# A change to a kernel

A Trainium2 kernel in raw Bass. Each change is traced through the code before it is run; then its result is given, and at the end why.

## The inputs

From the reference program:

~~~python
kernel_name = 'mk_xattn_ffn_d1_seqx_r4_8e6f6d'
~~~

The reference program's inputs, by name, type and shape:

~~~text
x: float32 [2, 1024, 256]
ctx_1024: float32 [2, 77, 256]
L0_xattn_W: float32 [256, 256]
L0_xattn_b: float32 [256]
L0_ffn_wf: float32 [256, 256]
L0_ffn_uf: float32 [256, 256]
L0_ffn_bf: float32 [256]
L0_ffn_wi: float32 [256, 256]
L0_ffn_ui: float32 [256, 256]
L0_ffn_bi: float32 [256]
L0_ffn_wc: float32 [256, 256]
L0_ffn_uc: float32 [256, 256]
L0_ffn_bc: float32 [256]
L0_ffn_wo: float32 [256, 256]
L0_ffn_uo: float32 [256, 256]
L0_ffn_bo: float32 [256]
L0_ffn_in_c: float32 [256]
~~~

## The kernel

This version passes the check below.

~~~python
from contextlib import ExitStack
import concourse.bass as bass
from concourse import mybir
F32 = mybir.dt.float32
F32R = mybir.dt.float32r
ALU = mybir.AluOpType
ACT = mybir.ActivationFunctionType
AX = mybir.AxisListType
P = 128
STEPS, ROWS, D = 2, 1024, 256
KEYS = 77
KC = D // P
GROUPS = 2
SLAB = ROWS // GROUPS
TILES = SLAB // P
SLABS = GROUPS * STEPS
EPS = 1e-5
GATES = 3
HEAD = 3
RING = 4
CW_COLS = D + STEPS * KEYS
V_GATE, V_ATTN, V_C0, V_COUNT = 0, GATES * KC, GATES * KC + KC, GATES * KC + 2 * KC
def build(nc, x, xT, vec_cw, wT, uT, bo, out):
    with ExitStack() as ctx:
        def sb(name, shape, dt=F32):
            return ctx.enter_context(nc.sbuf_tensor(name, shape, dt))
        def psum(name):
            return ctx.enter_context(nc.psum_tensor(name, [P, 512], F32))
        def sem(name):
            return ctx.enter_context(nc.semaphore(name))
        X = sb("X", [P, SLABS, TILES, D])
        XT = sb("XT", [P, 2, KC, SLAB])
        vec_CW = sb("vec_CW", [P, V_COUNT + KC * CW_COLS])
        vec = vec_CW[:, 0:V_COUNT]
        CW = vec_CW[:, V_COUNT:].rearrange("p (k c) -> p k c", k=KC)
        W = sb("W", [P, KC, HEAD + 1, D])
        U = sb("U", [P, KC, HEAD + 1, D])
        W_hi = sb("W_hi", [P, KC, HEAD + 1, D], F32R)
        W_lo = sb("W_lo", [P, KC, HEAD + 1, D], F32R)
        U_hi = sb("U_hi", [P, KC, HEAD + 1, D], F32R)
        U_lo = sb("U_lo", [P, KC, HEAD + 1, D], F32R)
        bo_all = sb("bo_all", [P, D])
        ident = sb("ident", [P, P])
        mean_w = sb("mean_w", [P, P])
        neg_half = sb("neg_half", [P, TILES])
        T_T = sb("T_T", [P, KC, STEPS * KEYS])
        Tc_T = sb("Tc_T", [P, KC, STEPS * KEYS])
        w_stats = sb("w_stats", [P, KC, 6])
        w_mean = sb("w_mean", [P, KC, 2])
        W_c = sb("W_c", [P, KC, D])
        b_c = sb("b_c", [P, KC])
        T_rows = sb("T_rows", [KEYS, STEPS, D])
        bias0 = sb("bias0", [P, GATES * KC])
        bias1 = sb("bias1", [P, GATES * KC])
        bias_u = sb("bias_u", [P, GATES * KC])
        st1 = sb("st1", [P, SLABS, TILES, 6])
        mv1 = sb("mv1", [P, SLABS, TILES, 2])
        ve1 = sb("ve1", [P, SLABS, TILES])
        rstd1 = sb("rstd1", [P, SLABS, TILES])
        st2 = sb("st2", [P, SLABS, TILES, 6])
        mv2 = sb("mv2", [P, SLABS, TILES, 2])
        ve2 = sb("ve2", [P, SLABS, TILES])
        rstd2 = sb("rstd2", [P, SLABS, TILES])
        row_max = sb("row_max", [P, SLABS, TILES])
        exp_bias = sb("exp_bias", [P, SLABS, TILES])
        row_sum = sb("row_sum", [P, SLABS, TILES])
        row_rec = sb("row_rec", [P, SLABS, TILES])
        probs = sb("probs", [P, SLABS, TILES, KEYS])
        probs_n = sb("probs_n", [P, SLABS, TILES, KEYS])
        probs_T = sb("probs_T", [KEYS, 2, SLAB])
        H = sb("H", [P, 2, TILES, D])
        HT_hi = sb("HT_hi", [P, SLABS, KC, SLAB], F32R)
        HT_lo = sb("HT_lo", [P, SLABS, KC, SLAB], F32R)
        gate = sb("gate", [P, GATES, KC, SLAB])
        keep = sb("keep", [P, KC, SLAB])
        add = sb("add", [P, KC, SLAB])
        C = sb("C", [P, 2, KC, SLAB])
        C_hi = sb("C_hi", [P, 2, KC, SLAB], F32R)
        C_lo = sb("C_lo", [P, 2, KC, SLAB], F32R)
        head = sb("head", [P, TILES, STEPS, D])
        warm = sb("warm", [P, 1])
        p_scores = psum("p_scores")
        p_probsT = psum("p_probsT")
        p_slab = [psum(f"p_slab{k}") for k in range(2)]
        p_ring = [psum(f"p_ring{k}") for k in range(RING)]
        p_head_c = [p_scores, p_probsT, *p_slab]
        p_t = (p_slab[1], p_ring[2])
        p_tc = (p_probsT, p_slab[0])
        p_bmean = p_ring[1]
        def p_score(s, a):
            return p_ring[0] if s == 1 else p_ring[3] if a == 2 else p_scores
        def p_turn(s, a):
            return p_ring[2] if (s, a) == (0, 2) else p_probsT
        def p_att(s):
            return (p_ring[3], p_ring[2]) if s == 1 else p_slab
        def p_hT(s, a):
            return p_ring[1:3] if (s, a) == (0, 2) else p_slab
        def parts(s):
            return ((0, 2), (2, TILES)) if s == 0 else ((0, TILES),)
        def quarters(s, a, k):
            return KC * (a // 2) + k + 1 if s == 0 else 2 * KC * s + 2 * (k + 1)
        l_bo, l_w, l_u, l_wo, l_uo = (sem(n) for n in ("l_bo", "l_w", "l_u", "l_wo", "l_uo"))
        l_cw = [sem(f"l_cw{k}") for k in range(KC)]
        l_x = {(s, a): sem(f"l_x{s}_{a}") for s in range(SLABS) for a, _ in parts(s)}
        l_xT = {(s, a): sem(f"l_xT{s}_{a}") for s in range(SLABS) for a, _ in parts(s)}
        stored = [sem(f"stored{j}") for j in range(TILES)]
        s_warm = sem("s_warm")
        s_zero = sem("s_zero")
        s_ident = sem("s_ident")
        s_half = sem("s_half")
        s_mean = sem("s_mean")
        s_whi = sem("s_whi")
        s_wlo = sem("s_wlo")
        s_head_hi = sem("s_head_hi")
        s_head_lo = sem("s_head_lo")
        s_uhi = sem("s_uhi")
        s_ulo = sem("s_ulo")
        s_wst = sem("s_wst")
        s_wmean = sem("s_wmean")
        s_bmean = sem("s_bmean")
        s_bc = sem("s_bc")
        s_tps = sem("s_tps")
        s_tT = sem("s_tT")
        s_wc = sem("s_wc")
        s_tcps = sem("s_tcps")
        s_trows = sem("s_trows")
        s_tc = sem("s_tc")
        s_trc = sem("s_trc")
        s_bps = sem("s_bps")
        s_bu = sem("s_bu")
        s_bias = sem("s_bias")
        s_st1, s_mv1, s_ve1, s_rstd1 = (sem(n) for n in ("s_st1", "s_mv1", "s_ve1", "s_rstd1"))
        s_scores = sem("s_scores")
        s_max = sem("s_max")
        s_ebias = sem("s_ebias")
        s_exp = sem("s_exp")
        s_rec = sem("s_rec")
        s_pn = sem("s_pn")
        s_pT = sem("s_pT")
        s_pTc = sem("s_pTc")
        s_att = sem("s_att")
        s_x1 = sem("s_x1")
        s_st2, s_mv2, s_ve2, s_rstd2 = (sem(n) for n in ("s_st2", "s_mv2", "s_ve2", "s_rstd2"))
        s_h = sem("s_h")
        s_hT = sem("s_hT")
        s_hhi = sem("s_hhi")
        s_hlo = sem("s_hlo")
        s_ring = sem("s_ring")
        s_act = sem("s_act")
        s_keep = sem("s_keep")
        s_add = sem("s_add")
        s_c = sem("s_c")
        s_chi = sem("s_chi")
        s_clo = sem("s_clo")
        s_hc = sem("s_hc")
        s_hb = sem("s_hb")
        s_pre = sem("s_pre")
        s_tanh = sem("s_tanh")
        s_y = [sem("s_y_pool"), sem("s_y_dve")]
        first = {("gates", 0, 0): 0, ("gates", 0, 1): 6, ("gates", 1, 0): 12, ("head", 0): 18,
                 ("gates", 1, 1): 22, ("head", 1): 28}
        def taken(n):
            return n + 1 - TILES * sum(first["head", g] < n for g in range(GROUPS))
        def gate_of(i):
            return i // GATES, i % GATES
        block = ctx.enter_context(nc.Block())
        @block.sync
        def _(sp):
            n = V_COUNT + CW_COLS
            sp.dma_start(vec_CW[:, 0:n], vec_cw[:, 0:n]).then_inc(l_cw[0], 16)
            sp.dma_start(vec_CW[:, n:], vec_cw[:, n:]).then_inc(l_cw[1], 16)
            def load_slab(s):
                if s >= 2:
                    sp.wait_ge(s_scores, TILES * (s - 1))
                for a, b in parts(s):
                    g, t = s // STEPS, s % STEPS
                    rows = x[t, g * SLAB:(g + 1) * SLAB, :].rearrange("(p j) d -> p j d", j=TILES)
                    sp.dma_start(X[:, s, a:b], rows[:, a:b]).then_inc(l_x[s, a], 16)
                    sp.dma_start(XT[:, s % 2, :, a * P:b * P], xT[:, s, :, a * P:b * P]).then_inc(l_xT[s, a], 16)
            load_slab(0)
            sp.dma_start(W[:, :, 0:GATES], wT[:, :, 0:GATES]).then_inc(l_w, 16)
            load_slab(1)
            sp.dma_start(U[:, :, 0:GATES], uT[:, :, 0:GATES]).then_inc(l_u, 16)
            load_slab(2)
            sp.dma_start(U[:, :, HEAD], uT[:, :, HEAD]).then_inc(l_uo, 16)
            sp.dma_start(W[:, :, HEAD], wT[:, :, HEAD]).then_inc(l_wo, 16)
            sp.dma_start(bo_all[:], bo.to_broadcast([P, D])).then_inc(l_bo, 16)
            load_slab(3)
            for g in range(GROUPS):
                for j in range(TILES):
                    sp.wait_ge(s_y[j % 2], g * TILES // 2 + j // 2 + 1)
                    rows = out[:, g * SLAB:(g + 1) * SLAB, :].rearrange("t (p j) d -> p j t d", j=TILES)
                    sp.dma_start(rows[:, j], X[:, STEPS * g:STEPS * (g + 1), j]).then_inc(stored[j], 16)
            for j in range(TILES):
                sp.wait_ge(stored[j], 16 * GROUPS)
        @block.gpsimd
        def _(pool):
            nc.gpsimd.memset(ident[:], 0.0).then_inc(s_zero, 1)
            pool.wait_ge(s_zero, 1)
            nc.gpsimd.affine_select(out=ident[:], in_=ident[:], compare_op=ALU.not_equal, fill=1.0, base=0,
                                    pattern=[[-1, P]], channel_multiplier=1).then_inc(s_ident, 1)
            nc.gpsimd.memset(neg_half[:], -0.5).then_inc(s_half, 1)
            pool.wait_ge(s_half, 1)
            def deviation1(s):
                for a, b in parts(s):
                    pool.wait_ge(s_mv1, TILES * s + b)
                    nc.gpsimd.tensor_scalar(ve1[:, s, a:b], mv1[:, s, a:b, 1], EPS, 1.0, ALU.add,
                                            ALU.mult).then_inc(s_ve1, b - a)
                    pool.wait_ge(s_ve1, TILES * s + b)
                    nc.gpsimd.tensor_tensor(rstd1[:, s, a:b], ve1[:, s, a:b], neg_half[:, a:b],
                                            ALU.pow).then_inc(s_rstd1, b - a)
            def deviation2(s):
                for a, b in parts(s):
                    pool.wait_ge(s_mv2, TILES * s + b)
                    nc.gpsimd.tensor_scalar(ve2[:, s, a:b], mv2[:, s, a:b, 1], EPS, 1.0, ALU.add,
                                            ALU.mult).then_inc(s_ve2, b - a)
                    pool.wait_ge(s_ve2, TILES * s + b)
                    nc.gpsimd.tensor_tensor(rstd2[:, s, a:b], ve2[:, s, a:b], neg_half[:, a:b],
                                            ALU.pow).then_inc(s_rstd2, b - a)
            def lo(w_lo, w, w_hi, ready, count, done):
                pool.wait_ge(ready, count)
                nc.gpsimd.tensor_tensor(w_lo, w, w_hi.bitcast(F32), ALU.subtract).then_inc(done, 1)
            def w_lo(k):
                lo(W_lo[:, k, 0:GATES], W[:, k, 0:GATES], W_hi[:, k, 0:GATES], s_whi, k + 1, s_wlo)
            def u_lo(k):
                lo(U_lo[:, k, 0:GATES], U[:, k, 0:GATES], U_hi[:, k, 0:GATES], s_uhi, k + 1, s_ulo)
            def output(g, j):
                pool.wait_ge(s_tanh, TILES * g + j + 1)
                x1 = X[:, STEPS * g:STEPS * (g + 1), j]
                nc.gpsimd.tensor_tensor(x1, head[:, j], x1, ALU.add).then_inc(s_y[j % 2], 1)
            deviation1(0)
            deviation1(1)
            w_lo(0)
            deviation2(0)
            w_lo(1)
            deviation1(2)
            u_lo(0)
            deviation2(1)
            u_lo(1)
            deviation1(3)
            deviation2(2)
            lo(W_lo[:, :, HEAD], W[:, :, HEAD], W_hi[:, :, HEAD], s_head_hi, 1, s_head_lo)
            lo(U_lo[:, :, HEAD], U[:, :, HEAD], U_hi[:, :, HEAD], s_head_hi, 2, s_head_lo)
            deviation2(3)
            for g in range(GROUPS):
                for j in range(0, TILES, 2):
                    output(g, j)
        @block.scalar
        def _(act):
            act.wait_ge(s_warm, 1)
            nc.scalar.activation(warm[:], warm[:], ACT.Exp).then_inc(s_warm, 1)
            def exponentials(s):
                for a, b in parts(s):
                    act.wait_ge(s_ebias, TILES * s + b)
                    for j in range(a, b):
                        e = nc.scalar.activation(probs[:, s, j], p_score(s, a)[:, j * KEYS:(j + 1) * KEYS], ACT.Exp,
                                                 bias=exp_bias[:, s, j:j + 1], scale=rstd1[:, s, j:j + 1],
                                                 accum_out=row_sum[:, s, j:j + 1])
                        e.then_inc(s_exp, 1)
            def probs_T_copy(s):
                if s >= 2:
                    act.wait_ge(s_att, 2 * (s - 1))
                for a, b in parts(s):
                    act.wait_ge(s_pT, TILES * s + b)
                    nc.scalar.copy(probs_T[:, s % 2, a * P:b * P], p_turn(s, a)[0:KEYS, a * P:b * P]).then_inc(s_pTc, b - a)
            def h_hi(s):
                for a, b in parts(s):
                    for k in range(KC):
                        act.wait_ge(s_hT, quarters(s, a, k))
                        nc.scalar.copy(HT_hi[:, s, k, a * P:b * P], p_hT(s, a)[k][:, a * P:b * P]).then_inc(s_hhi, (b - a) // 2)
            def gate_tanh(g, t, i):
                n = first["gates", g, t] + i
                oc, q = gate_of(i)
                act.wait_ge(s_ring, n + 1)
                if (t, i) == (0, 0):
                    act.wait_ge(s_bias, 4)
                if (g, t) != (0, 0):
                    act.wait_ge(s_keep, 4 * g + 2 * t + oc - 1)
                    act.wait_ge(s_add, 4 * g + 2 * t + oc - 1)
                bias = (bias0, bias1)[t]
                c = q * KC + oc
                nc.scalar.activation(gate[:, q, oc], p_ring[n % RING][:], ACT.Tanh, bias=bias[:, c:c + 1],
                                     scale=1.0 if q == 2 else 0.5).then_inc(s_act, 1)
            def c_hi(g, t, oc):
                act.wait_ge(s_c, 4 * g + 2 * t + oc + 1)
                if g == 1 and t == 0:
                    act.wait_ge(s_ring, 12)
                if g == 1 and t == 1:
                    act.wait_ge(s_hc, TILES)
                nc.scalar.mul(C_hi[:, t, oc], C[:, t, oc], 0.5).then_inc(s_chi, 1)
            def head_tanh(g, j):
                act.wait_ge(s_pre, TILES * g + j + 1)
                nc.scalar.activation(head[:, j], head[:, j], ACT.Tanh).then_inc(s_tanh, 1)
            def w_hi(k):
                act.wait_ge(l_w, 16)
                nc.scalar.copy(W_hi[:, k, 0:GATES], W[:, k, 0:GATES]).then_inc(s_whi, 1)
            def u_hi(k):
                act.wait_ge(l_u, 16)
                nc.scalar.copy(U_hi[:, k, 0:GATES], U[:, k, 0:GATES]).then_inc(s_uhi, 1)
            act.wait_ge(s_tps, KC)
            for oc in range(KC):
                nc.scalar.add(T_T[:, oc], p_t[oc][:, 0:STEPS * KEYS], vec[:, V_ATTN + oc:V_ATTN + oc + 1]).then_inc(s_tT, 1)
            act.wait_ge(s_trows, 1)
            nc.scalar.copy(T_rows[:], p_slab[0][0:KEYS, :].rearrange("p (t d) -> p t d", t=STEPS)).then_inc(s_trc, 1)
            exponentials(0)
            probs_T_copy(0)
            w_hi(0)
            w_hi(1)
            exponentials(1)
            h_hi(0)
            probs_T_copy(1)
            u_hi(0)
            u_hi(1)
            gate_tanh(0, 0, 0)
            gate_tanh(0, 0, 1)
            exponentials(2)
            gate_tanh(0, 0, 2)
            h_hi(1)
            gate_tanh(0, 0, 3)
            probs_T_copy(2)
            c_hi(0, 0, 0)
            gate_tanh(0, 0, 4)
            gate_tanh(0, 0, 5)
            c_hi(0, 0, 1)
            act.wait_ge(l_wo, 16)
            nc.scalar.copy(W_hi[:, :, HEAD], W[:, :, HEAD]).then_inc(s_head_hi, 1)
            act.wait_ge(l_uo, 16)
            nc.scalar.copy(U_hi[:, :, HEAD], U[:, :, HEAD]).then_inc(s_head_hi, 1)
            gate_tanh(0, 1, 0)
            exponentials(3)
            gate_tanh(0, 1, 1)
            h_hi(2)
            gate_tanh(0, 1, 2)
            probs_T_copy(3)
            gate_tanh(0, 1, 3)
            c_hi(0, 1, 0)
            gate_tanh(0, 1, 4)
            gate_tanh(0, 1, 5)
            c_hi(0, 1, 1)
            for i in range(4):
                gate_tanh(1, 0, i)
            c_hi(1, 0, 0)
            gate_tanh(1, 0, 4)
            h_hi(3)
            gate_tanh(1, 0, 5)
            c_hi(1, 0, 1)
            for j in range(TILES):
                head_tanh(0, j)
            for i in range(5):
                gate_tanh(1, 1, i)
            c_hi(1, 1, 0)
            gate_tanh(1, 1, 5)
            c_hi(1, 1, 1)
            for j in range(TILES):
                head_tanh(1, j)
        @block.vector
        def _(dve):
            nc.vector.memset(warm[:], 0.0).then_inc(s_warm, 1)
            nc.vector.memset(mean_w[:], 1.0 / D).then_inc(s_mean, 1)
            def stats1(s, a=0, b=TILES):
                dve.wait_ge(l_x[s, a if s == 0 else 0], 16)
                for j in range(a, b):
                    nc.vector.bn_stats(st1[:, s, j], X[:, s, j]).then_inc(s_st1, 1)
                for j in range(a, b):
                    dve.wait_ge(s_st1, TILES * s + j + 1)
                    nc.vector.bn_aggr(mv1[:, s, j], st1[:, s, j]).then_inc(s_mv1, 1)
            def score_max(s):
                for a, b in parts(s):
                    dve.wait_ge(s_scores, TILES * s + b)
                    nc.vector.tensor_reduce(row_max[:, s, a:b],
                                            p_score(s, a)[:, a * KEYS:b * KEYS].rearrange("p (j k) -> p j k", j=b - a),
                                            AX.X, ALU.max).then_inc(s_max, b - a)
                    dve.wait_ge(s_max, TILES * s + b)
                    dve.wait_ge(s_rstd1, TILES * s + b)
                    nc.vector.scalar_tensor_tensor(exp_bias[:, s, a:b], row_max[:, s, a:b], -1.0, rstd1[:, s, a:b],
                                                   ALU.mult, ALU.mult).then_inc(s_ebias, b - a)
            def normalise(s, a=0, b=TILES):
                dve.wait_ge(s_exp, TILES * s + b)
                nc.vector.reciprocal(row_rec[:, s, a:b], row_sum[:, s, a:b]).then_inc(s_rec, b - a)
                dve.wait_ge(s_rec, TILES * s + b)
                rec = row_rec[:, s, a:b].unsqueeze(2).to_broadcast([P, b - a, KEYS])
                nc.vector.tensor_tensor(probs_n[:, s, a:b], probs[:, s, a:b], rec, ALU.mult).then_inc(s_pn, b - a)
            def stats2(s, tiles):
                for j in tiles:
                    dve.wait_ge(s_st2, TILES * s + j + 1)
                    nc.vector.bn_aggr(mv2[:, s, j], st2[:, s, j]).then_inc(s_mv2, 1)
            def residual(s):
                for i in range(2):
                    tiles = (2 * i, 2 * i + 1)
                    dve.wait_ge(s_att, 2 * s + i + 1)
                    nc.vector.scalar_tensor_tensor(X[:, s, 2 * i:2 * i + 2],
                                                   p_att(s)[i][:].rearrange("p (j d) -> p j d", j=2), 0.0,
                                                   X[:, s, 2 * i:2 * i + 2], ALU.max, ALU.add).then_inc(s_x1, 1)
                    dve.wait_ge(s_x1, 2 * s + i + 1)
                    for j in tiles:
                        nc.vector.bn_stats(st2[:, s, j], X[:, s, j]).then_inc(s_st2, 1)
                    if (s, i) == (0, 0):
                        stats2(s, tiles)
                stats2(s, range(2 if s == 0 else 0, TILES))
            def layernorm(s):
                if s >= 2:
                    dve.wait_ge(s_hT, 2 * KC * (s - 1))
                for a, b in parts(s):
                    dve.wait_ge(s_rstd2, TILES * s + b)
                    for j in range(a, b):
                        nc.vector.tensor_scalar(H[:, s % 2, j], X[:, s, j], mv2[:, s, j, 0:1], rstd2[:, s, j:j + 1],
                                                ALU.subtract, ALU.mult).then_inc(s_h, 1)
            def h_lo(s):
                for a, b in parts(s):
                    for k in range(KC):
                        dve.wait_ge(s_hhi, quarters(s, a, k))
                        c = slice(a * P, b * P)
                        nc.vector.tensor_tensor(HT_lo[:, s, k, c], p_hT(s, a)[k][:, c], HT_hi[:, s, k, c].bitcast(F32),
                                                ALU.subtract).then_inc(s_hlo, (b - a) // 2)
            def state(g, t, oc):
                n = first["gates", g, t] + GATES * oc
                done = 4 * g + 2 * t + oc
                dve.wait_ge(s_act, taken(n))
                if done >= 2:
                    dve.wait_ge(s_c, done - 1)
                if t == 0:
                    nc.vector.tensor_scalar(keep[:, oc], gate[:, 0, oc], 1.0, vec[:, V_C0 + oc:V_C0 + oc + 1],
                                            ALU.add, ALU.mult).then_inc(s_keep, 1)
                else:
                    nc.vector.scalar_tensor_tensor(keep[:, oc], gate[:, 0, oc], 1.0, C[:, 0, oc],
                                                   ALU.add, ALU.mult).then_inc(s_keep, 1)
                dve.wait_ge(s_act, taken(n + GATES - 1))
                nc.vector.scalar_tensor_tensor(add[:, oc], gate[:, 1, oc], 1.0, gate[:, 2, oc],
                                               ALU.add, ALU.mult).then_inc(s_add, 1)
                dve.wait_ge(s_keep, done + 1)
                dve.wait_ge(s_add, done + 1)
                if g == 1:
                    dve.wait_ge(s_clo, 2 * t + oc + 1)
                nc.vector.scalar_tensor_tensor(C[:, t, oc], keep[:, oc], (1.0, 0.5)[t], add[:, oc],
                                               ALU.mult, ALU.add).then_inc(s_c, 1)
            def c_lo(g, t, oc):
                dve.wait_ge(s_chi, 4 * g + 2 * t + oc + 1)
                nc.vector.scalar_tensor_tensor(C_lo[:, t, oc], C[:, t, oc], 0.5, C_hi[:, t, oc].bitcast(F32),
                                               ALU.mult, ALU.subtract).then_inc(s_clo, 1)
            def head_bias(g, j):
                if (g, j) == (0, 0):
                    dve.wait_ge(l_bo, 16)
                n = first["head", g] + j
                dve.wait_ge(s_ring, n + 1)
                if g == 1:
                    dve.wait_ge(s_y[j % 2], j // 2 + 1)
                b = bo_all[:].unsqueeze(1).to_broadcast([P, STEPS, D])
                nc.vector.tensor_tensor(head[:, j], p_ring[n % RING][:].rearrange("p (t d) -> p t d", t=STEPS), b,
                                        ALU.add).then_inc(s_hb, 1)
            def head_sum(g, j):
                dve.wait_ge(s_hc, TILES * g + j + 1)
                dve.wait_ge(s_hb, TILES * g + j + 1)
                c = p_head_c[j][:, 0:D].unsqueeze(1).to_broadcast([P, STEPS, D])
                nc.vector.tensor_tensor(head[:, j], head[:, j], c, ALU.add).then_inc(s_pre, 1)
            def output(g, j):
                dve.wait_ge(s_tanh, TILES * g + j + 1)
                x1 = X[:, STEPS * g:STEPS * (g + 1), j]
                nc.vector.tensor_tensor(x1, head[:, j], x1, ALU.add).then_inc(s_y[j % 2], 1)
            for k in range(KC):
                dve.wait_ge(l_cw[k], 16)
                nc.vector.bn_stats(w_stats[:, k], CW[:, k, 0:D]).then_inc(s_wst, 1)
            for k in range(KC):
                dve.wait_ge(s_wst, k + 1)
                nc.vector.bn_aggr(w_mean[:, k], w_stats[:, k]).then_inc(s_wmean, 1)
            for k in range(KC):
                dve.wait_ge(s_wmean, k + 1)
                nc.vector.tensor_scalar(W_c[:, k], CW[:, k, 0:D], w_mean[:, k, 0:1], None,
                                        ALU.subtract).then_inc(s_wc, 1)
            dve.wait_ge(s_bmean, 1)
            nc.vector.tensor_tensor(b_c[:], vec[:, V_ATTN:V_ATTN + KC], p_bmean[:, 0:1].to_broadcast([P, KC]),
                                    ALU.subtract).then_inc(s_bc, 1)
            for oc in range(KC):
                dve.wait_ge(s_tcps, oc + 1)
                dve.wait_ge(s_bc, 1)
                nc.vector.tensor_scalar(Tc_T[:, oc], p_tc[oc][:, 0:STEPS * KEYS], b_c[:, oc:oc + 1], None,
                                        ALU.add).then_inc(s_tc, 1)
            for a, b in parts(0):
                stats1(0, a, b)
            score_max(0)
            normalise(0, 0, 2)
            stats1(1, 0, 2)
            normalise(0, 2, TILES)
            stats1(1, 2, TILES)
            residual(0)
            score_max(1)
            layernorm(0)
            normalise(1)
            n = 2 * KC
            nc.vector.tensor_scalar(bias1[:, 0:n], vec[:, 0:n], 0.5, None, ALU.mult).then_inc(s_bias, 1)
            nc.vector.tensor_copy(bias1[:, n:], vec[:, n:n + KC]).then_inc(s_bias, 1)
            dve.wait_ge(s_bps, KC)
            nc.vector.tensor_tensor(bias_u[:], p_ring[1][:, 0:GATES * KC], vec[:, 0:GATES * KC], ALU.add).then_inc(s_bu, 1)
            dve.wait_ge(s_bu, 1)
            nc.vector.tensor_scalar(bias0[:, 0:n], bias_u[:, 0:n], 0.5, None, ALU.mult).then_inc(s_bias, 1)
            nc.vector.tensor_copy(bias0[:, n:], bias_u[:, n:]).then_inc(s_bias, 1)
            h_lo(0)
            stats1(2)
            residual(1)
            score_max(2)
            layernorm(1)
            normalise(2)
            stats1(3)
            h_lo(1)
            state(0, 0, 0)
            c_lo(0, 0, 0)
            residual(2)
            state(0, 0, 1)
            c_lo(0, 0, 1)
            layernorm(2)
            score_max(3)
            h_lo(2)
            normalise(3)
            state(0, 1, 0)
            residual(3)
            c_lo(0, 1, 0)
            state(0, 1, 1)
            c_lo(0, 1, 1)
            layernorm(3)
            state(1, 0, 0)
            c_lo(1, 0, 0)
            h_lo(3)
            state(1, 0, 1)
            c_lo(1, 0, 1)
            for g in range(GROUPS):
                if g == 1:
                    for oc in range(KC):
                        state(1, 1, oc)
                        c_lo(1, 1, oc)
                for j in range(TILES - 1):
                    head_bias(g, j)
                for j in range(TILES - 1):
                    head_sum(g, j)
                output(g, 1)
                head_bias(g, TILES - 1)
                head_sum(g, TILES - 1)
                output(g, 3)
        @block.tensor
        def _(pe):
            mm = nc.tensor.matmul
            def scores(s, a, b):
                t = s % STEPS
                pe.wait_ge(l_xT[s, a], 16)
                pe.wait_ge(s_tc, KC)
                if s >= 2:
                    pe.wait_ge(s_exp, TILES * (2 * s - 3))
                for j in range(a, b):
                    for k in range(KC):
                        last = mm(p_score(s, a)[:, j * KEYS:(j + 1) * KEYS], XT[:, s % 2, k, j * P:(j + 1) * P],
                                  Tc_T[:, k, t * KEYS:(t + 1) * KEYS], start=(k == 0), stop=(k == KC - 1))
                last.then_inc(s_scores, b - a)
            def probs_turn(s):
                for a, b in parts(s):
                    pe.wait_ge(s_pn, TILES * s + b)
                    if s >= 1:
                        pe.wait_ge(s_pTc, TILES * s)
                    if (s, a) == (0, 2):
                        pe.wait_ge(s_tT, KC)
                    for j in range(a, b):
                        last = nc.tensor.transpose(p_turn(s, a)[0:KEYS, j * P:(j + 1) * P], probs_n[:, s, j], ident[:])
                    last.then_inc(s_pT, b - a)
            def attend(s):
                if s == 0:
                    pe.wait_ge(s_trc, 1)
                if s == 1:
                    pe.wait_ge(s_exp, TILES)
                if s >= 2:
                    pe.wait_ge(s_hlo, 2 * KC * s)
                for j in range(TILES):
                    if (s, j) == (1, 2):
                        pe.wait_ge(s_hlo, 2 * KC)
                    if j % 2 == 0:
                        pe.wait_ge(s_pTc, TILES * s + (2 if (s, j) == (0, 0) else TILES))
                    a = mm(p_att(s)[j // 2][:, (j % 2) * D:(j % 2 + 1) * D], probs_T[:, s % 2, j * P:(j + 1) * P],
                           T_rows[:, s % STEPS], start=True, stop=True)
                    if j % 2:
                        a.then_inc(s_att, 1)
            def h_turn(s):
                if s == 0:
                    pe.wait_ge(s_x1, 2)
                    pe.wait_ge(s_bu, 1)
                    pe.wait_ge(s_pTc, TILES)
                if s == 1:
                    pe.wait_ge(s_hlo, 2 * KC)
                for a, b in parts(s):
                    pe.wait_ge(s_h, TILES * s + b)
                    for k in range(KC):
                        for j in range(a, b):
                            last = nc.tensor.transpose(p_hT(s, a)[k][:, j * P:(j + 1) * P],
                                                       H[:, s % 2, j, k * P:(k + 1) * P], ident[:])
                        last.then_inc(s_hT, (b - a) // 2)
            def split3(k):
                return ((0, 0), (0, 1), (1, 0))
            def wait_bank(n):
                for g in range(GROUPS):
                    if 0 <= n - RING - first["head", g] < TILES:
                        pe.wait_ge(s_hb, TILES * g + n - RING - first["head", g] + 1)
                        return
                if n >= RING:
                    pe.wait_ge(s_act, taken(n - RING))
            def gate_w(g, t, i):
                oc, q = gate_of(i)
                n = first["gates", g, t] + i
                s = STEPS * g + t
                if n == 0:
                    pe.wait_ge(s_exp, 2 * TILES)
                    pe.wait_ge(s_wlo, KC)
                if n in (2, 3):
                    pe.wait_ge(s_x1, 4)
                wait_bank(n)
                for k in range(KC):
                    pe.wait_ge(s_hlo, quarters(s, parts(s)[-1][0], k))
                    for a, b in split3(k):
                        last = mm(p_ring[n % RING][:], (W_hi, W_lo)[a][:, k, q, oc * P:(oc + 1) * P],
                                  (HT_hi, HT_lo)[b][:, s, k], start=(k == 0 and a == b),
                                  stop=(t == 0 and k == KC - 1 and a == 1))
                if t == 0:
                    last.then_inc(s_ring, 1)
            def gate_u(g, i):
                oc, q = gate_of(i)
                n = first["gates", g, 1] + i
                if g == 0 and i == 0:
                    pe.wait_ge(s_ulo, KC)
                for k in range(KC):
                    if i == 0:
                        pe.wait_ge(s_clo, 4 * g + k + 1)
                    for a, b in split3(k):
                        last = mm(p_ring[n % RING][:], (U_hi, U_lo)[a][:, k, q, oc * P:(oc + 1) * P],
                                  (C_hi, C_lo)[b][:, 0, k], start=False, stop=(k == KC - 1 and a == 1))
                last.then_inc(s_ring, 1)
            def head_w(g, j):
                n = first["head", g] + j
                wait_bank(n)
                if (g, j) == (0, 0):
                    pe.wait_ge(s_head_lo, 2)
                for t in range(STEPS):
                    for k in range(KC):
                        for a, b in split3(k):
                            last = mm(p_ring[n % RING][:, t * D:(t + 1) * D],
                                      (HT_hi, HT_lo)[a][:, STEPS * g + t, k, j * P:(j + 1) * P],
                                      (W_hi, W_lo)[b][:, k, HEAD], start=(k == 0 and a == b),
                                      stop=(k == KC - 1 and a == 1))
                last.then_inc(s_ring, 1)
            def head_c_part(g, j):
                if g == 0:
                    pe.wait_ge(*((s_exp, TILES * SLABS), (s_pTc, TILES * SLABS), (s_hlo, 2 * KC * SLABS),
                                 (s_hlo, 2 * KC * SLABS))[j])
                else:
                    pe.wait_ge(s_pre, j + 1)
                for k in range(KC):
                    if j == 0:
                        pe.wait_ge(s_clo, 4 * g + 2 + k + 1)
                    for a, b in split3(k):
                        last = mm(p_head_c[j][:, 0:D], (C_hi, C_lo)[a][:, 1, k, j * P:(j + 1) * P],
                                  (U_hi, U_lo)[b][:, k, HEAD], start=(k == 0 and a == b),
                                  stop=(k == KC - 1 and a == 1))
                last.then_inc(s_hc, 1)
            def keep_warm(n, bank):
                ones = nc.const_aps.tensor(1.0, [P, P], mybir.dt.bfloat16)
                for _ in range(n):
                    mm(bank[:, 0:P], ones, ones, start=True, stop=True)
            def u_c0(oc):
                pe.wait_ge(l_u, 16)
                for q in range(GATES):
                    c = q * KC + oc
                    for k in range(KC):
                        last = mm(p_ring[1][:, c:c + 1], U[:, k, q, oc * P:(oc + 1) * P],
                                  vec[:, V_C0 + k:V_C0 + k + 1], start=(k == 0), stop=(k == KC - 1))
                last.then_inc(s_bps, 1)
            keep_warm(28, p_ring[0])
            def t_transposed(w, ready, banks, done):
                for k in range(KC):
                    pe.wait_ge(*ready[k])
                    for oc in range(KC):
                        last = mm(banks[oc][:, 0:STEPS * KEYS], w[:, k, oc * P:(oc + 1) * P], CW[:, k, D:],
                                  start=(k == 0), stop=(k == KC - 1))
                        if k == KC - 1:
                            last.then_inc(done, 1)
            t_transposed(CW, ((l_cw[0], 16), (l_cw[1], 16)), p_t, s_tps)
            pe.wait_ge(s_mean, 1)
            for oc in range(KC):
                last = mm(p_bmean[:, 0:1], mean_w[:], vec[:, V_ATTN + oc:V_ATTN + oc + 1], start=(oc == 0),
                          stop=(oc == KC - 1))
            last.then_inc(s_bmean, 1)
            t_transposed(W_c, ((s_wc, 1), (s_wc, 2)), p_tc, s_tcps)
            scores(0, 0, 2)
            pe.wait_ge(s_ident, 1)
            pe.wait_ge(s_tT, KC)
            for t in range(STEPS):
                for oc in range(KC):
                    last = nc.tensor.transpose(p_slab[0][0:KEYS, t * D + oc * P:t * D + (oc + 1) * P],
                                               T_T[:, oc, t * KEYS:(t + 1) * KEYS], ident[:])
            last.then_inc(s_trows, 1)
            scores(0, 2, TILES)
            keep_warm(14, p_slab[1])
            probs_turn(0)
            keep_warm(6, p_ring[3])
            attend(0)
            scores(1, 0, TILES)
            scores(2, 0, TILES)
            u_c0(0)
            keep_warm(10, p_ring[3])
            u_c0(1)
            keep_warm(10, p_ring[3])
            h_turn(0)
            probs_turn(1)
            gate_w(0, 0, 0)
            attend(1)
            gate_w(0, 0, 1)
            gate_w(0, 0, 2)
            gate_w(0, 0, 3)
            h_turn(1)
            probs_turn(2)
            gate_w(0, 0, 4)
            gate_w(0, 0, 5)
            attend(2)
            for i in range(4):
                gate_w(0, 1, i)
            scores(3, 0, TILES)
            gate_u(0, 0)
            gate_u(0, 1)
            gate_w(0, 1, 4)
            h_turn(2)
            gate_u(0, 2)
            gate_w(0, 1, 5)
            probs_turn(3)
            gate_u(0, 3)
            attend(3)
            gate_u(0, 4)
            gate_u(0, 5)
            for i in range(5):
                gate_w(1, 0, i)
            h_turn(3)
            gate_w(1, 0, 5)
            for g in range(GROUPS):
                if g == 1:
                    for i in range(4):
                        gate_w(1, 1, i)
                    gate_u(1, 0)
                    gate_u(1, 1)
                    gate_w(1, 1, 4)
                    gate_u(1, 2)
                    gate_w(1, 1, 5)
                    for i in range(3, 6):
                        gate_u(1, i)
                for j in range(TILES - 1):
                    head_w(g, j)
                for j in range(TILES - 1):
                    head_c_part(g, j)
                head_w(g, TILES - 1)
                head_c_part(g, TILES - 1)
def kernel(**inputs):
    import numpy as np
    import concourse.bacc as bacc
    from concourse.bass_utils import run_bass_kernel_spmd
    def rows(name):
        return np.asarray(inputs[name])
    def chunks(a):
        return a.reshape(KC, P, -1).transpose(1, 0, 2)
    x = rows("x")
    xT = x.reshape(STEPS, GROUPS, P, TILES, KC, P).transpose(5, 1, 0, 4, 3, 2).reshape(P, SLABS, KC, SLAB)
    wT = np.stack([chunks(rows("L0_ffn_" + n).T) for n in ("wf", "wi", "wc", "wo")], axis=2)
    uT = np.stack([chunks(rows("L0_ffn_" + n).T) for n in ("uf", "ui", "uc", "uo")], axis=2)
    vecs = np.concatenate([rows(n).reshape(KC, P).T for n in
                           ("L0_ffn_bf", "L0_ffn_bi", "L0_ffn_bc", "L0_xattn_b", "L0_ffn_in_c")], axis=1)
    w_ctx = np.concatenate([chunks(rows("L0_xattn_W").T), chunks(rows("ctx_1024").reshape(-1, D).T)], axis=2)
    vec_cw = np.concatenate([vecs, w_ctx.reshape(P, -1)], axis=1)
    arrays = {"x": x, "xT": xT, "vec_cw": vec_cw, "wT": wT, "uT": uT,
              "bo": rows("L0_ffn_bo").reshape(1, D)}
    arrays = {n: np.ascontiguousarray(a) for n, a in arrays.items()}
    nc = bacc.Bacc("TRN2", target_bir_lowering=False, num_devices=1)
    aps = {n: nc.dram_tensor(n, a.shape, F32, kind="ExternalInput").ap() for n, a in arrays.items()}
    out = nc.dram_tensor("out", x.shape, F32, kind="ExternalOutput").ap()
    build(nc, out=out, **aps)
    r = run_bass_kernel_spmd(nc, [arrays], core_ids=[0])
    return r.results[0]["out"]
~~~

## The check

Each version is built for the chip and then run in the instruction-level simulator with its race detector on. The run must end, and the outputs must be finite and agree with the reference within bounds. A version can fail by a data race, a semaphore race, a deadlock, NaN or inf, wrong values, a read of memory that it has not written, or a refusal by the build. The simulator fills memory that was never written with NaN and refuses most reads of bytes that still belong to an earlier tile.

## Change 1, to the kernel above

~~~diff
--- before.py
+++ after.py
@@ -88,7 +88,7 @@
         p_tc = (p_probsT, p_slab[0])
         p_bmean = p_ring[1]
         def p_score(s, a):
-            return p_ring[0] if s == 1 else p_ring[3] if a == 2 else p_scores
+            return p_ring[0] if s == 1 else p_ring[3] if (s, a) == (0, 2) else p_scores
         def p_turn(s, a):
             return p_ring[2] if (s, a) == (0, 2) else p_probsT
         def p_att(s):
@@ -176,11 +176,12 @@
                     g, t = s // STEPS, s % STEPS
                     rows = x[t, g * SLAB:(g + 1) * SLAB, :].rearrange("(p j) d -> p j d", j=TILES)
                     sp.dma_start(X[:, s, a:b], rows[:, a:b]).then_inc(l_x[s, a], 16)
+                    if s == 1:
+                        sp.dma_start(W[:, :, 0:GATES], wT[:, :, 0:GATES]).then_inc(l_w, 16)
                     sp.dma_start(XT[:, s % 2, :, a * P:b * P], xT[:, s, :, a * P:b * P]).then_inc(l_xT[s, a], 16)
             load_slab(0)
-            sp.dma_start(W[:, :, 0:GATES], wT[:, :, 0:GATES]).then_inc(l_w, 16)
+            sp.dma_start(U[:, :, 0:GATES], uT[:, :, 0:GATES]).then_inc(l_u, 16)
             load_slab(1)
-            sp.dma_start(U[:, :, 0:GATES], uT[:, :, 0:GATES]).then_inc(l_u, 16)
             load_slab(2)
             sp.dma_start(U[:, :, HEAD], uT[:, :, HEAD]).then_inc(l_uo, 16)
             sp.dma_start(W[:, :, HEAD], wT[:, :, HEAD]).then_inc(l_wo, 16)
@@ -249,22 +250,25 @@
         def _(act):
             act.wait_ge(s_warm, 1)
             nc.scalar.activation(warm[:], warm[:], ACT.Exp).then_inc(s_warm, 1)
-            def exponentials(s):
+            def exponentials(s, first_j=0, end_j=TILES):
                 for a, b in parts(s):
-                    act.wait_ge(s_ebias, TILES * s + b)
+                    a, b = max(a, first_j), min(b, end_j)
+                    if a >= b:
+                        continue
+                    act.wait_ge(s_ebias, TILES * s + (b if s == 0 else TILES))
                     for j in range(a, b):
                         e = nc.scalar.activation(probs[:, s, j], p_score(s, a)[:, j * KEYS:(j + 1) * KEYS], ACT.Exp,
                                                  bias=exp_bias[:, s, j:j + 1], scale=rstd1[:, s, j:j + 1],
                                                  accum_out=row_sum[:, s, j:j + 1])
                         e.then_inc(s_exp, 1)
-            def probs_T_copy(s):
+            def probs_T_copy(s, which=None):
                 if s >= 2:
                     act.wait_ge(s_att, 2 * (s - 1))
-                for a, b in parts(s):
+                for a, b in (which,) if which else parts(s):
                     act.wait_ge(s_pT, TILES * s + b)
                     nc.scalar.copy(probs_T[:, s % 2, a * P:b * P], p_turn(s, a)[0:KEYS, a * P:b * P]).then_inc(s_pTc, b - a)
-            def h_hi(s):
-                for a, b in parts(s):
+            def h_hi(s, which=None):
+                for a, b in (which,) if which else parts(s):
                     for k in range(KC):
                         act.wait_ge(s_hT, quarters(s, a, k))
                         nc.scalar.copy(HT_hi[:, s, k, a * P:b * P], p_hT(s, a)[k][:, a * P:b * P]).then_inc(s_hhi, (b - a) // 2)
@@ -303,14 +307,17 @@
             act.wait_ge(s_trows, 1)
             nc.scalar.copy(T_rows[:], p_slab[0][0:KEYS, :].rearrange("p (t d) -> p t d", t=STEPS)).then_inc(s_trc, 1)
             exponentials(0)
-            probs_T_copy(0)
+            probs_T_copy(0, (0, 2))
+            u_hi(0)
+            probs_T_copy(0, (2, 4))
+            u_hi(1)
             w_hi(0)
             w_hi(1)
-            exponentials(1)
-            h_hi(0)
+            h_hi(0, (0, 2))
+            exponentials(1, 0, 2)
+            h_hi(0, (2, 4))
+            exponentials(1, 2, 4)
             probs_T_copy(1)
-            u_hi(0)
-            u_hi(1)
             gate_tanh(0, 0, 0)
             gate_tanh(0, 0, 1)
             exponentials(2)
@@ -397,10 +404,10 @@
                     if (s, i) == (0, 0):
                         stats2(s, tiles)
                 stats2(s, range(2 if s == 0 else 0, TILES))
-            def layernorm(s):
+            def layernorm(s, which=None):
                 if s >= 2:
                     dve.wait_ge(s_hT, 2 * KC * (s - 1))
-                for a, b in parts(s):
+                for a, b in (which,) if which else parts(s):
                     dve.wait_ge(s_rstd2, TILES * s + b)
                     for j in range(a, b):
                         nc.vector.tensor_scalar(H[:, s % 2, j], X[:, s, j], mv2[:, s, j, 0:1], rstd2[:, s, j:j + 1],
@@ -482,9 +489,6 @@
             normalise(0, 2, TILES)
             stats1(1, 2, TILES)
             residual(0)
-            score_max(1)
-            layernorm(0)
-            normalise(1)
             n = 2 * KC
             nc.vector.tensor_scalar(bias1[:, 0:n], vec[:, 0:n], 0.5, None, ALU.mult).then_inc(s_bias, 1)
             nc.vector.tensor_copy(bias1[:, n:], vec[:, n:n + KC]).then_inc(s_bias, 1)
@@ -493,7 +497,11 @@
             dve.wait_ge(s_bu, 1)
             nc.vector.tensor_scalar(bias0[:, 0:n], bias_u[:, 0:n], 0.5, None, ALU.mult).then_inc(s_bias, 1)
             nc.vector.tensor_copy(bias0[:, n:], bias_u[:, n:]).then_inc(s_bias, 1)
+            layernorm(0, (0, 2))
+            score_max(1)
+            layernorm(0, (2, 4))
             h_lo(0)
+            normalise(1)
             stats1(2)
             residual(1)
             score_max(2)
@@ -539,7 +547,7 @@
             mm = nc.tensor.matmul
             def scores(s, a, b):
                 t = s % STEPS
-                pe.wait_ge(l_xT[s, a], 16)
+                pe.wait_ge(l_xT[s, a if s == 0 else 0], 16)
                 pe.wait_ge(s_tc, KC)
                 if s >= 2:
                     pe.wait_ge(s_exp, TILES * (2 * s - 3))
@@ -548,8 +556,8 @@
                         last = mm(p_score(s, a)[:, j * KEYS:(j + 1) * KEYS], XT[:, s % 2, k, j * P:(j + 1) * P],
                                   Tc_T[:, k, t * KEYS:(t + 1) * KEYS], start=(k == 0), stop=(k == KC - 1))
                 last.then_inc(s_scores, b - a)
-            def probs_turn(s):
-                for a, b in parts(s):
+            def probs_turn(s, which=None):
+                for a, b in (which,) if which else parts(s):
                     pe.wait_ge(s_pn, TILES * s + b)
                     if s >= 1:
                         pe.wait_ge(s_pTc, TILES * s)
@@ -574,14 +582,15 @@
                            T_rows[:, s % STEPS], start=True, stop=True)
                     if j % 2:
                         a.then_inc(s_att, 1)
-            def h_turn(s):
-                if s == 0:
-                    pe.wait_ge(s_x1, 2)
-                    pe.wait_ge(s_bu, 1)
-                    pe.wait_ge(s_pTc, TILES)
+            def h_turn(s, which=None):
                 if s == 1:
                     pe.wait_ge(s_hlo, 2 * KC)
-                for a, b in parts(s):
+                for a, b in (which,) if which else parts(s):
+                    if (s, a) == (0, 0):
+                        pe.wait_ge(s_x1, 2)
+                    if (s, a) == (0, 2):
+                        pe.wait_ge(s_bu, 1)
+                        pe.wait_ge(s_pTc, TILES)
                     pe.wait_ge(s_h, TILES * s + b)
                     for k in range(KC):
                         for j in range(a, b):
@@ -658,13 +667,14 @@
                 ones = nc.const_aps.tensor(1.0, [P, P], mybir.dt.bfloat16)
                 for _ in range(n):
                     mm(bank[:, 0:P], ones, ones, start=True, stop=True)
-            def u_c0(oc):
+            def u_c0(oc, bank):
                 pe.wait_ge(l_u, 16)
                 for q in range(GATES):
                     c = q * KC + oc
                     for k in range(KC):
                         last = mm(p_ring[1][:, c:c + 1], U[:, k, q, oc * P:(oc + 1) * P],
                                   vec[:, V_C0 + k:V_C0 + k + 1], start=(k == 0), stop=(k == KC - 1))
+                        keep_warm(1, bank)
                 last.then_inc(s_bps, 1)
             keep_warm(28, p_ring[0])
             def t_transposed(w, ready, banks, done):
@@ -691,21 +701,21 @@
                                                T_T[:, oc, t * KEYS:(t + 1) * KEYS], ident[:])
             last.then_inc(s_trows, 1)
             scores(0, 2, TILES)
-            keep_warm(14, p_slab[1])
-            probs_turn(0)
-            keep_warm(6, p_ring[3])
+            u_c0(0, p_slab[1])
+            probs_turn(0, (0, 2))
+            u_c0(1, p_slab[1])
+            probs_turn(0, (2, 4))
             attend(0)
             scores(1, 0, TILES)
-            scores(2, 0, TILES)
-            u_c0(0)
             keep_warm(10, p_ring[3])
-            u_c0(1)
-            keep_warm(10, p_ring[3])
-            h_turn(0)
+            scores(2, 0, 2)
+            h_turn(0, (0, 2))
+            scores(2, 2, 4)
+            h_turn(0, (2, 4))
+            gate_w(0, 0, 0)
             probs_turn(1)
-            gate_w(0, 0, 0)
+            gate_w(0, 0, 1)
             attend(1)
-            gate_w(0, 0, 1)
             gate_w(0, 0, 2)
             gate_w(0, 0, 3)
             h_turn(1)
~~~

### Trace

1. The hunks, in order.
- `p_score`: the `p_ring[3]` case narrows from `a == 2` to `(s, a) == (0, 2)`.
- SP: the W load moves inside `load_slab(1)`, and the U load moves ahead of that slab.
- ACT helpers: `exponentials` gains a tile range; `probs_T_copy` and `h_hi` gain `which`.
- ACT order: `u_hi(0)` goes between the slab 0 copies and `u_hi(1)` after them, and `h_hi(0)` is interleaved with `exponentials(1)`.
- DVE: `layernorm` gains `which`. The bias block moves ahead of `layernorm(0)`, `score_max(1)` goes between its halves, and `normalise(1)` follows `h_lo(0)`.
- PE helpers: `scores` indexes `l_xT[s, a if s == 0 else 0]`; `probs_turn` and `h_turn` gain `which`, and the `h_turn` waits are split; `u_c0` gains a warm bank.
- PE order: `u_c0` moves before the turns, `scores(2)` is split around `h_turn(0)`, and `gate_w(0,0,1)` comes before `attend(1)`.

2. Bank selection. `scores(2, 2, 4)` calls `p_score(2, 2)`, which now gives `p_scores`, the same bank as `p_score(2, 0)`, used by `score_max(2)` and `exponentials(2)`. For slab 1 every call gives `p_ring[0]`, including a=2 from `exponentials(1, 2, 4)`. `l_xT[2, 0]` exists because `parts(2)` is `((0, 4),)`. No missing key remains.

3. SP. `parts(1)` has one entry, so W is loaded once and `l_w` reaches 16, as `act.wait_ge(l_w, 16)` expects. U is loaded once on `l_u`. Does a load wait for work that needs a later load? `load_slab(2)` waits `s_scores` 4, produced by slab 0's two calls; `load_slab(3)` waits 8, which adds `scores(1)`. U, W and slab 1 are all issued before the first of these waits. Slab 2 overwrites `XT[:, 0]` only after all slab 0 scores. Split increments then run 2, 4, 8, 10, 12 from one in-order PE queue, and `score_max(2)` waits 12.

4. Early `u_c0`. It writes columns 0 to 5 of `p_ring[1]`; column 0 was `p_bmean`. The earlier `scores` waits `s_tc` 2, and the DVE increments that only after `dve.wait_ge(s_bc, 1)`, so the mean has been read. Each column does k=0 with start and k=1 without, with a `keep_warm` matmul between them. That matmul targets `p_slab[1]`, a different bank, and the Trainium skill's PSUM page confines a start's clearing to the written bank and quadrants. The partial column keeps its bits. Finished columns keep their data when the next start clears bits.

5. Is `p_slab[1]` free for those warm matmuls? It held `p_t[0]`, read by the T_T adds; `pe.wait_ge(s_tT, KC)` precedes them. `attend(0)` comes after both `u_c0` calls and overwrites with `start=True`. The operand U waits `l_u` 16. `keep_warm` is defined above `u_c0` in the same scope. Closed.

6. The probability turns for slab 0. `probs_turn(0, (0, 2))` waits `s_pn` 2 and writes `p_probsT`, whose old Tc data is covered by `s_tc`. The second call waits `s_pn` 4 and `s_tT` 2, then writes `p_ring[2]`. ACT copies these at `s_pT` 2 and 4, giving `s_pTc` 2 and 4. `u_hi(0)` between them waits only on U. `attend(0)` waits 2 and then 4. No cycle is formed: DVE reaches `normalise(0, 2, 4)` without PE's later work.

7. Does the moved bias block deadlock DVE? It stands after `residual(0)`, which needs `s_att` 1 and 2. `s_bps` 2 comes from `u_c0(1)`, before `attend(0)` on PE, so `dve.wait_ge(s_bps, KC)` is met. Then `s_bu` is incremented and all four `s_bias` increments follow. The first `gate_tanh` still waits 4.

8. First half of normalisation. `layernorm(0, (0, 2))` waits `s_rstd2` 2. Pool reaches `deviation2(0)` after `deviation1(1)` and `w_lo(0)`; these need `s_mv1` 8, given by `stats1(1, 2, 4)` before `residual(0)`, and `s_whi` 1, given by `w_hi(0)`. ACT reaches `w_hi(0)` after the slab 0 copies and loads alone. `s_h` becomes 2.

9. Split `h_turn(0)`. The first half writes `p_slab`, so its danger is the attention data still being read. `pe.wait_ge(s_x1, 2)` covers both residual reads. The removed `s_bu` and `s_pTc` waits concern `p_ring[1]` and `p_ring[2]`, touched only by the second half, where they now stand. That half follows and also waits `s_h` 4. It uses columns 256 to 511.

10. Cross-engine trip: ACT does `h_hi(0, (0, 2))` at `s_hT` 1 and 2, then `exponentials(1, 0, 2)` waits `s_ebias` 8. DVE's `score_max(1)` needs `s_scores` 8, incremented by `scores(1)` before the split `scores(2)`. It does not need the second `h_hi`, so ACT proceeds. DVE then does `layernorm(0, (2, 4))`, PE turns at `s_h` 4, and ACT does the second `h_hi` at `s_hT` 3 and 4. DVE's `h_lo(0)` waits `s_hhi` 1 to 4; ACT reaches 4 without needing `h_lo`. No cycle.

11. Are PSUM readers kept apart here? `score_max(1)` finishes reading `p_ring[0]` before `s_max`, then `s_ebias`; only afterwards does ACT read it, because both ranges wait 8. Each `h_lo` quarter waits for the matching `h_hi`, and ACT's next quarter uses another bank. The later ACT read is `p_ring[0]`, which `h_lo(0)` never touches. For `scores(2)` writing `p_scores`, `s_exp` 4 implies the exponentials and the maxima before them are finished.

12. `p_ring[3]` holds `scores(0, 2, 4)`. The remaining `keep_warm(10, p_ring[3])` follows `probs_turn(0, (2, 4))`, whose `s_pn` 4 depends on `s_exp` 4. Old scores are consumed. `attend(1)` writes the bank later on the same engine.

13. Gate order. `gate_w(0,0,0)` waits `s_exp` 8, `s_wlo` 2 and `s_hlo` 3 then 4. ACT's `exponentials(1, 2, 4)` gives 8 without needing a gate; Pool's `w_lo(1)` follows `deviation2(0)`. `probs_turn(1)` then waits `s_pn` 8; DVE's `normalise(1)` follows `h_lo(0)` and does not need PE again. Its target `p_probsT` is protected by `s_pTc` 4.

14. Does `gate_w(0,0,1)` before `attend(1)` overwrite h data in `p_ring[1]`? `wait_bank(1)` waits for nothing, but the preceding `gate_w(0,0,0)` already waited `s_hlo` 4, so both readers of `p_ring[1]` are finished. `attend(1)` uses `p_ring[3]` and `p_ring[2]`; `s_exp` 4 and `s_hlo` 4 close those. Its `s_pTc` 8 comes from `probs_T_copy(1)`, which on ACT precedes the first `gate_tanh`. `gate_w(0,0,2)` waits `s_x1` 4 from `residual(1)`.

15. New early SBUF writes: `U_hi` is written after `l_u`; Pool's `u_lo` waits `s_uhi`, and `gate_u` waits `s_ulo` 2, so operands are complete. `H`, `probs` and `exp_bias` keep separate slab indices or their earlier reuse waits. The semaphores keep their old totals, for example `s_hlo` 4 after slab 0 and `s_exp` 8 after slabs 0 and 1.

16. Weighing: no failure was found. The riskiest new access is `u_c0` and then the second `h_turn(0)` sharing `p_ring[1]`. It closes through `s_tc` for the mean, `pe.wait_ge(s_bu, 1)` for the bias sums, and `s_hlo` 4 before the gate. The interleaving of ACT, DVE and PE also resolves without a cycle. The forecast is a pass.

Verdict before the run: it passes the check (chance of passing: 92 in 100).

### Result

The version passed the check.

## Why change 1 passed

A near version read memory that it had not written, or went out of bounds:

~~~text
RuntimeError: Attempt to read data for psum tensor p_scores (id: 1) accessed memory that's partially uninitialized
~~~

From that version to this one:

~~~diff
--- before.py
+++ after.py
@@ -89,5 +89,5 @@
         p_bmean = p_ring[1]
         def p_score(s, a):
-            return p_ring[0] if s == 1 else p_ring[3] if a == 2 else p_scores
+            return p_ring[0] if s == 1 else p_ring[3] if (s, a) == (0, 2) else p_scores
         def p_turn(s, a):
             return p_ring[2] if (s, a) == (0, 2) else p_probsT
~~~

The easiest break lay in the split of slab 2's scores. The PE order now calls `scores(2, 0, 2)` and `scores(2, 2, 4)`, so `p_score` receives `a` = 2 for slab 2. `parts(2)` is still `((0, 4),)`, so `score_max(2)` reads `p_score(2, 0)[:, 0:308]` in one access, and `exponentials(2)` uses the same bank. Writer and reader must therefore get one bank from two values of `a`.

The line `p_ring[3] if (s, a) == (0, 2) else p_scores` ensures this: both calls return `p_scores`. In the near version the only differing line tested `a == 2`, so tiles 2 and 3 (columns 154 to 307) went to `p_ring[3]`. Slab 0 had written only columns 0 to 153 of `p_scores`, so the upper half was never written. This fits the message's "partially uninitialized" on `p_scores`. The reader is likely `score_max(2)`, since `exponentials(2)` waits for its `s_ebias`.

Before the change, `scores(2, 0, TILES)` passed `a` = 0, so the old test was sound there. The deciding rule comes from the code and the message: the reader's columns must have been written in the bank that it selects. The wait `s_scores` 12 counts tiles and does not see the bank.

The trace in hindsight. The forecast was right. Step 2 decided it: `p_score(2, 2)` gives the bank that `score_max(2)` and `exponentials(2)` read. Step 16 ranked `p_ring[1]` as riskier, yet the near run failed at the place closed in step 2. Step 7 is false in "all four `s_bias` increments follow": two, for `bias1`, stand before `dve.wait_ge(s_bps, KC)`, and two, for `bias0`, follow `dve.wait_ge(s_bu, 1)`; the final count is still 4. The pass supports the traced waits under the checker's schedule and settles nothing about the chip. No step rested on left-out lines.

To carry over. When a call is split by tile range and a helper picks the PSUM bank from the range start, evaluate that helper for each new start and compare it with the bank and columns that the unsplit readers use.
